# A change to a kernel

A Trainium2 kernel in raw Bass. Each change is traced through the code before it is run; then its result is given, and at the end why.

## The inputs

From the reference program:

~~~python
kernel_name = 'mk_flamingo_gated_d1_seqx_r4_e6f380'
~~~

The reference program's inputs, by name, type and shape:

~~~text
x: float32 [8, 512, 256]
ctx_1024: float32 [8, 512, 256]
g_xattn: float32 [1]
g_ffn: float32 [1]
L0_xattn_igate_w: float32 [8, 768]
L0_xattn_igate_b: float32 [8]
L0_xattn_fgate_w: float32 [8, 768]
L0_xattn_fgate_b: float32 [8]
L0_xattn_ln_scale: float32 [256]
L0_ffn_w1: float32 [8, 704, 256]
L0_ffn_w2: float32 [8, 256, 704]
L0_ffn_w3: float32 [8, 704, 256]
L0_ffn_new_w1: float32 [1, 704, 256]
L0_ffn_new_w2: float32 [1, 256, 704]
L0_ffn_new_w3: float32 [1, 704, 256]
L0_ffn_gate_weight: float32 [8, 256]
L0_ffn_new_gate_weight: float32 [1, 256]
L0_ffn_gate_bias: float32 [1]
~~~

## The kernel

This version passes the check below. Parts that the changes do not touch are left out, as marked.

~~~python
from contextlib import ExitStack
import concourse.bass as bass
from concourse import mybir
ALU = mybir.AluOpType
ACT = mybir.ActivationFunctionType
AX = mybir.AxisListType
F32 = mybir.dt.float32
BF16 = mybir.dt.bfloat16
I32 = mybir.dt.int32
U32 = mybir.dt.uint32
P = 128
NB, S, D, NH = 8, 512, 256, 8
DH = D // NH
DV = DH + 1
NC = S // P
NT = NB * NC
BH = NB * NH
TOK = NB * S
NE, HID, TOPK = 9, 704, 2
KD = D // P
HG = 4
NM = 6
HREM = HID - 5 * P
W13 = KD * 2 * HID
W2C = NM * D
WE = W13 + W2C
WALL = NE * WE
WCH = WALL // NT
SLOT = 256
FULL, HALF = 32, 8
GRP = FULL // HALF + 1
STEPS = FULL + HALF
NQ = 2 * FULL + HALF
W3 = 3
NAHEAD = 3
YW = D + 16
SKIP = 8192.0
LN_EPS, N_EPS, TOP_EPS = 1e-5, 1e-6, 1e-20
SCALE = float(1.0 / DH ** 0.5)
NEG = -1e30
def build(nc, x, kv, wgate, fib, lnrow, gsc, wroute, rbias, wts, out):
    with ExitStack() as ctx:
        def sb(name, shape, dt=F32):
            return ctx.enter_context(nc.sbuf_tensor(name, shape, dt))
        def sem(name):
            return ctx.enter_context(nc.semaphore(name))
        def dram(name, shape, dt):
            return nc.dram_tensor(name, shape, dt, kind="Internal").ap()
        e_d = dram("e_d", [BH, S], F32); dec_d = dram("dec_d", [BH, NC], F32)
        a_d = dram("a_d", [2 * NB, 3, HG, S], BF16); m_d = dram("m_d", [2 * NB, HG, 3, S], BF16)
        w_d = dram("w_d", [P, 2, WALL], BF16)
        y_d = dram("y_d", [TOK, YW], F32)
        bank = ctx.enter_context(nc.psum_tensor("bank", [P, 8, 512], F32))
# ... lines 54 to 57 left out
        maskb = sb("maskb", [P, P], BF16); sel12 = sb("sel12", [12, HG])
        selt = sb("selt", [12, HG]);
        eps_c = sb("eps_c", [P, 1]); neps_c = sb("neps_c", [P, 1]); revj = sb("revj", [P, NE]); one_c = sb("one_c", [P, 1])
        ones_row = sb("ones_row", [P, S])
        wg = sb("wg", [P, 6, 2 * NH]); wwin = sb("wwin", [P, 4, 3 * BH]); fib_s = sb("fib_s", [1, P])
        lnr = sb("lnr", [P, D]); gs = sb("gs", [P, 2]); tg = sb("tg", [P, 2]); lsg = sb("lsg", [P, D])
        wr = sb("wr", [P, KD, NE]); rb = sb("rb", [P, NE])
        col = sb("col", [P, NT, 2 * NH]); dec = sb("dec", [P, NB, 2, NC])
        h = sb("h", [P, NC, D])
        xc = [sb(f"xc{w}", [P, NC, D]) for w in range(2)]; st2 = sb("st2", [P, NC, 6]); st3 = sb("st3", [P, NC, 6])
        mv = sb("mv", [P, NC, 2, 2]); lv = sb("lv", [P, NC, 2]); rs = sb("rs", [P, NC, 2]); nb = sb("nb", [P, NC, 2])
        x2 = sb("x2", [P, NC, D]); y = sb("y", [P, NC, D])
        yT = [sb(f"yT{w}", [P, KD, P]) for w in range(2)]; lg = sb("lg", [P, NT, NE])
        attn_ctx = ExitStack()
        def attn(name, shape, dt=F32):
            return attn_ctx.enter_context(nc.sbuf_tensor(name, shape, dt))
        qT = attn("qT", [P, NB, NC, D]); kT = attn("kT", [P, NB, NC, D])
        vb = [attn(f"vb{w}", [P, NC, NH * DV]) for w in range(2)]; qE = [attn(f"qE{w}", [P, D]) for w in range(2)]
        asb = [attn(f"asb{w}", [24, 2, S], BF16) for w in range(2)]; mx = [attn(f"mx{w}", [24, 2, HG, S], BF16) for w in range(2)]
        vp = [attn(f"vp{w}", [P, 2, NH, DV], BF16) for w in range(2)]
        kw = [attn(f"kw{w}", [P, D]) for w in range(2)]; St = [attn(f"St{w}", [P, 2, HG * DV]) for w in range(2)]
        n1 = attn("n1", [P, NH]); n2 = attn("n2", [P, NH]); n3 = attn("n3", [P, NH])
        wst = [attn(f"wst{w}", [P, WCH]) for w in range(2)]
        whl = [attn(f"whl{w}", [P, 2, WCH], BF16) for w in range(2)]
        late_ctx = ExitStack()
        def late(name, shape, dt=F32):
            return late_ctx.enter_context(nc.sbuf_tensor(name, shape, dt))
        Dm = [[late(f"Dm{w}{g}", [P, 512]) for g in range(2)] for w in range(2)]
        Cm = [[late(f"Cm{w}{g}", [P, 512]) for g in range(2)] for w in range(2)]
        Ch = [late(f"Ch{k}", [P, 512], BF16) for k in range(4)]; Cl = [late(f"Cl{k}", [P, 512], BF16) for k in range(4)]
        EB = [late(f"EB{w}", [P, 2, S]) for w in range(2)]
# ... lines 89 to 93 left out
        def early(name, shape, dt=F32):
            return early_ctx.enter_context(nc.sbuf_tensor(name, shape, dt))
        xa = [early(f"xa{n}", [P, NC, D]) for n in range(NB)]
        qn = [(x2, y)[u // NC][:, u % NC, :] for u in range(8)]
        stA = early("stA", [P, NT, 6]); mvA = early("mvA", [P, NT, 2]); lvA = early("lvA", [P, NT]); rsA = early("rsA", [P, NT])
        early_ctx.close()
        gw = early("gw", [BH, S]); gn = early("gn", [BH, S])
        g1 = early("g1", [BH, S]); g2 = early("g2", [BH, S]); g3 = early("g3", [BH, S])
        ga = early("ga", [BH, S]); gm = early("gm", [BH, S]); lf = early("lf", [BH, S]); cs = early("cs", [BH, S])
        r1 = early("r1", [BH, S]); r2 = early("r2", [BH, S])
        early_ctx.close()
        attn_ctx.close()
        s_iota = sem("s_iota"); s_const = sem("s_const"); s_small = sem("s_small"); s_tanh = sem("s_tanh")
        s_wz = sem("s_wz"); s_mz = sem("s_mz"); s_sel = sem("s_sel"); s_wwin = sem("s_wwin"); s_lsg = sem("s_lsg")
        a_x = [sem(f"a_x{n}") for n in range(NB)]; a_k = [sem(f"a_k{n}") for n in range(NB)]
        a_st = sem("a_st"); a_mv = sem("a_mv"); a_lv = sem("a_lv"); a_rs = sem("a_rs"); a_q = sem("a_q")
        a_tr = sem("a_tr"); a_qt = sem("a_qt"); a_gp = sem("a_gp")
        g_act = sem("g_act"); g_pl = sem("g_pl"); g_dve = sem("g_dve"); g_am = sem("g_am"); g_col = sem("g_col")
        g_dec = sem("g_dec"); g_e = sem("g_e"); s_dec = sem("s_dec"); g_cols = sem("g_cols")
        b_kv = [sem(f"b_kv{w}") for w in range(2)]
        b_am = [sem(f"b_am{w}") for w in range(2)]; b_e = [sem(f"b_e{w}") for w in range(2)]; b_qe = sem("b_qe")
        b_dl = sem("b_dl"); b_s = sem("b_s"); b_D = sem("b_D"); b_C = sem("b_C")
        b_kw = sem("b_kw"); b_uz = sem("b_uz"); b_st = sem("b_st")
        b_h = sem("b_h"); b_n = sem("b_n"); b_ho = sem("b_ho")
        b_Ch = sem("b_Ch"); b_Cl = sem("b_Cl"); b_vh = sem("b_vh"); b_vl = sem("b_vl")
        w_in = [sem(f"w_in{w}") for w in range(2)]; w_hi = sem("w_hi"); w_lo = sem("w_lo")
# ... lines 120 to 124 left out
        def fence(eng):
            eng.sem_inc(s_pace, 1)
        def ge(eng, sem, val):
            if isinstance(val, int):
                if val > 0:
                    eng.wait_ge(sem, val)
                return
            eng.wait_ge(sem, val)
            if eng.engine in (nc.sync.engine, nc.gpsimd.engine):
                fence(eng)
# ... lines 135 to 138 left out
        yv = y_d[:, 0:D].rearrange("(t p) d -> p t d", p=P)
        def consts_pool(pool):
            nc.gpsimd.iota(rowj[:, :], [[1, P]], base=0, channel_multiplier=0,
                           allow_small_or_imprecise_dtypes=True).then_inc(s_iota, 1)
            nc.gpsimd.iota(pcol[:, :], [[1, 1]], base=0, channel_multiplier=1,
                           allow_small_or_imprecise_dtypes=True).then_inc(s_iota, 1)
            nc.gpsimd.iota(tokp1[:, :], [[P, NT]], base=1, channel_multiplier=1,
                           allow_small_or_imprecise_dtypes=True).then_inc(s_iota, 1)
            nc.gpsimd.iota(pairj[:, :].rearrange("p (g j) -> p g j", j=2), [[1, HALF // 2], [0, 2]], base=FULL,
                           channel_multiplier=0, allow_small_or_imprecise_dtypes=True).then_inc(s_iota, 1)
            nc.gpsimd.memset(wwin[:, :, :], 0.0).then_inc(s_wz, 1)
            for w in range(2):
                nc.gpsimd.memset(mx[w][:, :, :, :], 0.0).then_inc(s_mz, 1)
                nc.gpsimd.memset(asb[w][:, :, :], 1.0).then_inc(s_mz, 1)
        NCONST = 13
        def consts_dve(dve):
            nc.vector.memset(eps_c[:, :], LN_EPS).then_inc(s_const, 1)
            nc.vector.memset(one_c[:, :], 1.0).then_inc(s_const, 1)
            nc.vector.memset(ones_row[:, :], 1.0).then_inc(s_const, 1)
            nc.vector.memset(onesb[:, :], 1.0).then_inc(s_const, 1)
            dve.wait_ge(s_iota, 4)
            nc.vector.tensor_copy(rowjb[:, :], rowj[:, :]).then_inc(s_const, 1)
            nc.vector.tensor_scalar(identf[:, :], rowj[:, :], pcol[:, 0:1], None, ALU.is_equal).then_inc(s_const, 1)
            nc.vector.tensor_scalar(identb[:, :], rowj[:, :], pcol[:, 0:1], None, ALU.is_equal).then_inc(s_const, 1)
            nc.vector.tensor_scalar(upperb[:, :], rowj[:, :], pcol[:, 0:1], None, ALU.is_gt).then_inc(s_const, 1)
            nc.vector.tensor_scalar(maskb[:, :], rowj[:, :], pcol[:, 0:1], NEG, ALU.is_lt, ALU.mult).then_inc(s_const, 1)
            dve.wait_ge(s_const, 9)
            nc.vector.tensor_tensor(selt[:, :], identf[0:12, 0:4], identf[0:12, 4:8], ALU.add).then_inc(s_const, 1)
            dve.wait_ge(s_const, 10)
            nc.vector.tensor_tensor(sel12[:, :], selt[:, :], identf[0:12, 8:12], ALU.add).then_inc(s_const, 1)
            nc.vector.memset(neps_c[:, :], N_EPS).then_inc(s_const, 1)
            nc.vector.tensor_scalar(revj[:, :], rowj[:, 0:NE], -1.0, 16.0, ALU.mult, ALU.add).then_inc(s_const, 1)
        def wwin_dve(dve):
            dve.wait_ge(s_small, 16 * 6)
            dve.wait_ge(s_wz, 1)
            for n, i in enumerate((1, 0)):
                dst = wwin[:, :, BH * (n + 1):BH * (n + 1) + NH]
                gate = wg[:, :, i * NH:(i + 1) * NH]
                nc.vector.tensor_copy(dst[:, 0:2, :], gate[:, 0:2, :]).then_inc(s_wwin, 1)
                nc.vector.tensor_tensor(dst[:, 2:4, :], gate[:, 2:4, :], gate[:, 4:6, :], ALU.add).then_inc(s_wwin, 1)
        def mx_act(act, w):
            act.wait_ge(s_mz, 2 * w + 1)
            nc.scalar.copy(mx[w][0:12, :, :, :], sel12[:, :].unsqueeze(1).unsqueeze(3).to_broadcast([12, 2, HG, S])).then_inc(s_sel, 1)
        def lsg_dve(dve):
            dve.wait_ge(s_tanh, 1)
            nc.vector.tensor_scalar(lsg[:, :], lnr[:, :], tg[:, 0:1], None, ALU.mult).then_inc(s_lsg, 1)
        def consts_act(act):
            act.wait_ge(s_small, 16 * 6)
            nc.scalar.activation(tg[:, :], gs[:, :], ACT.Tanh).then_inc(s_tanh, 1)
        def a_x_sync(sp, n):
            sp.dma_start(xa[n][:, :, :], x_v[:, n * NC:(n + 1) * NC, :]).then_inc(a_x[n], 16)
        def a_k_sync(sp, n):
            sp.dma_start(kT[:, n, :, :], k_v[:, n * NC:(n + 1) * NC, 0:D]).then_inc(a_k[n], 16)
        def a_stats_dve(dve, n):
            ge(dve, a_x[n], 16)
            for c in range(NC):
                nc.vector.bn_stats(stA[:, n * NC + c, :], xa[n][:, c, :]).then_inc(a_st, 1)
            ge(dve, a_st, n * NC + NC)
            for c in range(NC):
                nc.vector.bn_aggr(mvA[:, n * NC + c, :], stA[:, n * NC + c, :]).then_inc(a_mv, 1)
        def a_qn_dve(dve, n):
            ge(dve, a_rs, n + 1)
            ge(dve, a_tr, n * 2 - 2)
            for c in range(NC):
                t = n * NC + c
                nc.vector.tensor_scalar(qn[(n % 2) * NC + c][:, :], xa[n][:, c, :], mvA[:, t, 0:1], rsA[:, t:t + 1],
                                        ALU.subtract, ALU.mult).then_inc(a_q, 1)
        def a_norm_act(act, n):
            ts = slice(n * NC, (n + 1) * NC)
            ge(act, a_mv, n * NC + NC)
            nc.scalar.activation(lvA[:, ts], mvA[:, ts, 1], ACT.Ln, bias=eps_c[:, 0:1]).then_inc(a_lv, 1)
            ge(act, a_lv, n + 1)
            nc.scalar.activation(rsA[:, ts], lvA[:, ts], ACT.Exp, scale=-0.5).then_inc(a_rs, 1)
        def a_qt_act(act, n):
            for v in range(2):
                ge(act, a_tr, n * 2 + (v + 1))
                nc.scalar.copy(qT[:, n, 2 * v:2 * v + 2, :].rearrange("p c d -> p (c d)"),
                               bank[:, 2 * (n % 2) + v, :]).then_inc(a_qt, 1)
        GATES = bank[:, 4, :]
        def a_pe_bias(pe):
            pe.wait_ge(s_small, 16 * 6)
            nc.tensor.matmul(GATES, fib_s[0:1, :], ones_row[0:1, :], start=True, stop=False)
        def a_pe_gates(pe, n):
            o = BH - n * NH
            ge(pe, a_k[n], 16)
            for k in range(KD):
                nc.tensor.matmul(GATES, wwin[:, KD + k, o:o + P], kT[:, n, :, k * P:(k + 1) * P], start=False, stop=False)
            ge(pe, a_qt, n * 2 + 2)
            for k in range(KD):
                mm = nc.tensor.matmul(GATES, wwin[:, k, o:o + P], qT[:, n, :, k * P:(k + 1) * P], start=False,
                                      stop=(n == NB - 1 and k == KD - 1))
            mm.then_inc(a_gp, 1)
        def a_pe_turn(pe, n):
            for v in range(2):
                ge(pe, a_q, n * NC + (2 * v + 2))
                ge(pe, a_qt, n * 2 + (v - 3))
                for j in range(2):
                    for k in range(KD):
                        mm = nc.tensor.transpose(bank[:, 2 * (n % 2) + v, (2 * j + k) * P:(2 * j + k + 1) * P],
                                                 qn[(n % 2) * NC + 2 * v + j][:, k * P:(k + 1) * P], identf[:, :])
                mm.then_inc(a_tr, 1)
        def ends(t):
            return t[:, :].rearrange("p (c s) -> p c s", c=NC)[:, :, P - 1:P]
# ... lines 242 to 265 left out
                else:
                    nc.scalar.activation(dst, src, ACT.Identity, bias=neps_c[:, 0:1]).then_inc(g_cols, 1)
        def g_pe_all(pe):
            pe.wait_ge(g_act, 7)
            for k, src in enumerate((gw, gn)):
                for c in range(NC):
                    mm = nc.tensor.transpose(bank[:, 2 + k, c * BH:(c + 1) * BH], src[:, c * P:(c + 1) * P],
                                             identf[0:BH, 0:BH])
            mm.then_inc(g_col, 1)
            pe.wait_ge(b_uz, 1)
            b_s_pe(pe, 0)
            pe.wait_ge(s_sel, 2)
            b_dl_pe(pe, 0)
            pe.wait_ge(g_cols, 2)
        def g_dvef(dve):
            V = nc.vector
            dve.wait_ge(g_act, 3)
            V.scalar_tensor_tensor(lf[:, :], GATES[0:BH, :], 0.0, g3[:, :], ALU.min, ALU.subtract).then_inc(g_dve, 1)
            dve.wait_ge(g_dve, 1)
            V.tensor_tensor_scan(cs[:, :], ones_row[0:BH, :], lf[:, :], 0.0, ALU.mult, ALU.add).then_inc(g_dve, 1)
            dve.wait_ge(g_dve, 2)
            V.tensor_tensor(ga[:, :], GATES[BH:2 * BH, :], cs[:, :], ALU.subtract).then_inc(g_dve, 1)
            dve.wait_ge(g_dve, 3)
            V.tensor_tensor_scan(gm[:, :], ga[:, :], ga[:, :], -3e38, ALU.max, ALU.max).then_inc(g_dve, 1)
            dve.wait_ge(g_dve, 4)
            c4 = lambda t: t[:, :].rearrange("p (c s) -> p c s", c=NC)
            m_end = ends(gm)
            me = c4(gm)[:, :, P - 1]
            V.memset(gd[:, 0:1], 0.0).then_inc(g_dve, 1)
            V.tensor_tensor(gd[:, 1:NC], me[:, 0:NC - 1], me[:, 1:NC], ALU.subtract).then_inc(g_dve, 1)
            V.tensor_scalar(mp[0][:, :], gm[:, :], -1.0, None, ALU.mult).then_inc(g_dve, 1)
            V.memset(g2[:, 0:P], 0.0).then_inc(g_dve, 1)
            V.memset(bank[:, 4:6, UO:UO + HG * DV], 0.0).then_inc(b_uz, 1)
            V.tensor_tensor(c4(g2)[:, 1:NC, :], m_end[:, 0:NC - 1, :].to_broadcast([BH, NC - 1, P]), c4(gm)[:, 1:NC, :],
                            ALU.subtract).then_inc(g_dve, 1)
            V.tensor_tensor(c4(g1), c4(ga), m_end.to_broadcast([BH, NC, P]), ALU.subtract).then_inc(g_dve, 1)
            V.tensor_tensor(g3[:, :], cs[:, :], gm[:, :], ALU.add).then_inc(g_dve, 1)
            dve.wait_ge(g_dve, 7)
            V.scalar_tensor_tensor(r2[:, :], gm[:, :], -1.0, mp[0][:, :], ALU.mult, ALU.subtract).then_inc(g_dve, 1)
            dve.wait_ge(g_dve, 12)
            V.tensor_copy(mp[1][:, :], r2[:, :]).then_inc(g_dve, 1)
            dve.wait_ge(g_dve, 13)
            V.tensor_tensor(mp[2][:, :], r2[:, :], mp[1][:, :], ALU.subtract).then_inc(g_dve, 1)
        def g_pool(pool):
            G = nc.gpsimd
            pool.wait_ge(g_dve, 3)
            G.tensor_copy(ap[0][:, :], ga[:, :]).then_inc(g_pl, 1)
            pool.wait_ge(g_pl, 1)
            G.tensor_tensor(r1[:, :], ga[:, :], ap[0][:, :], ALU.subtract).then_inc(g_pl, 1)
            pool.wait_ge(g_pl, 2)
            G.tensor_copy(ap[1][:, :], r1[:, :]).then_inc(g_pl, 1)
            pool.wait_ge(g_pl, 3)
            G.tensor_tensor(ap[2][:, :], r1[:, :], ap[1][:, :], ALU.subtract).then_inc(g_pl, 1)
        def g_sync(sp):
            for k in range(3):
                sp.wait_ge(g_pl, (1, 3, 4)[k])
                sp.dma_start(a_d[:, k, :, :], ap[k][:, :]).then_inc(g_am, 16)
                sp.wait_ge(g_dve, (7, 13, 14)[k])
                sp.dma_start(m_d[:, :, k, :], mp[k][:, :]).then_inc(g_am, 16)
                if k == 0:
                    sp.wait_ge(g_act, 4)
                    sp.dma_start(dec_d, gdx[:, :]).then_inc(g_dec, 16)
                    sp.wait_ge(g_act, 5)
                    sp.dma_start(e_d, gE[:, :]).then_inc(g_e, 16)
        def g_e_sync(sp):
            sp.wait_ge(g_dec, 16)
            for j in range(HG):
                src = dec_d.rearrange("(b g j) c -> j b g c", g=2, j=HG)[j:j + 1]
                sp.dma_start(dec[DH * j:DH * (j + 1), :, :, :], src.to_broadcast([DH, NB, 2, NC])).then_inc(s_dec, 16)
            sp.wait_ge(g_e, 16)
        UO = 2 * P
        LG0 = 2 * P
        vv = lambda t: vb[t // NC % 2][:, t % NC, :]
        hp = bank[:, 2, 0:NH * DV].rearrange("p (g h e) -> p g h e", g=2, e=DV)
        states = lambda t: t // NC * 3 + min(t % NC, 3)
        def b_am_sync(sp, b):
            w = b % 2
            sp.dma_start(asb[w][0:12, :, :], a_d[2 * b:2 * b + 2].rearrange("g k j s -> (k j) g s")).then_inc(b_am[w], 16)
            for j in range(HG):
                sp.dma_start(mx[w][12 + 3 * j:15 + 3 * j, :, j, :], m_d[2 * b:2 * b + 2, j].rearrange("g k s -> k g s")).then_inc(b_am[w], 16)
        def b_sync(sp, b):
            w = b % 2
            ge(sp, b_dl, 2 * NC * (b - 1))
            b_am_sync(sp, b)
            ge(sp, b_h, NC * (b - 1))
            sp.dma_start(vb[w][:, :, :], v_v[:, b * NC:(b + 1) * NC, D:D + NH * DV]).then_inc(b_kv[w], 16)
        def b_e_sync(sp, b):
            ge(sp, b_qe, (b - 1) * 3)
            src = e_d.rearrange("(b g j) s -> b j g s", g=2, j=HG)[b:b + 1].rearrange("o j g s -> (o j) g s")
            for j in range(HG):
                sp.dma_start(EB[b % 2][DH * j:DH * (j + 1), :, :], src[j:j + 1].to_broadcast([DH, 2, S])).then_inc(b_e[b % 2], 16)
        PIECE = {}
# ... lines 358 to 360 left out
        def w_sync(sp, n):
            w = n % 2
            ge(sp, w_hi, n - 1)
            ge(sp, w_lo, n - 1)
            sp.dma_start(wst[w][:, :], wts[:, n * WCH:(n + 1) * WCH]).then_inc(w_in[w], 16)
        def w_hi_act(act, n):
            w = n % 2
            ge(act, w_in[w], 16 * (n // 2) + 16)
            ge(act, w_out[w], 16 * (n // 2))
            nc.scalar.copy(whl[w][:, 0, :], wst[w][:, :]).then_inc(w_hi, 1)
        def w_store(act, n):
            w = n % 2
            ge(act, w_lo, n + 1)
            ge(act, w_hi, n + 1)
            act.dma_start(w_d[:, :, n * WCH:(n + 1) * WCH], whl[w][:, :, :]).then_inc(w_out[w], 16)
        def w_pool(pool, n):
            w = n % 2
            ge(pool, w_hi, n + 1)
            ge(pool, w_out[w], 16 * (n // 2))
            third = WCH // 3
            for i in range(3):
                cols = slice(i * third, (i + 1) * third)
                ins = nc.gpsimd.tensor_tensor(whl[w][:, 1, cols], wst[w][:, cols], whl[w][:, 0, cols], ALU.subtract)
            ins.then_inc(w_lo, 1)
        def b_s_pe(pe, t):
            b, c = t // NC, t % NC
            ge(pe, b_C, 2 * t)
            ge(pe, b_st, states(max(t - 1, 0)))
            for g in range(2):
                for j in range(HG):
                    rows = slice(DH * j, DH * (j + 1))
                    mm = nc.tensor.matmul(bank[:, 4 + j, g * P:(g + 1) * P], kT[rows, b, c, g * P:(g + 1) * P],
                                          qT[rows, b, c, g * P:(g + 1) * P], start=True, stop=True)
            if t and c:
                u = t - 1
                ge(pe, b_kw, states(u) + 1)
                for g in range(2):
                    for j in range(HG):
                        hd = g * HG + j
                        mm = nc.tensor.matmul(bank[DH * j:DH * (j + 1), 4 + g, UO + DV * j:UO + DV * (j + 1)],
                                              kw[u % 2][:, DH * hd:DH * (hd + 1)], vv(u)[:, DV * hd:DV * (hd + 1)],
                                              start=True, stop=True)
            mm.then_inc(b_s, 1)
        def b_dl_pe(pe, t):
            b, c = t // NC, t % NC
            w = b % 2
            ge(pe, b_am[w], (b // 2 + 1) * 16 * (1 + HG))
            for g in range(2):
                ge(pe, b_D, 2 * t + g - 1)
                dl = bank[:, g, :]
                nc.tensor.matmul(dl, identb[:, :], maskb[:, :].unsqueeze(1).to_broadcast([P, HG, P]),
                                 start=True, stop=False)
                nc.tensor.matmul(dl, asb[w][:, g, c * P:(c + 1) * P], mx[w][:, g, :, c * P:(c + 1) * P],
                                 start=False, stop=True).then_inc(b_dl, 1)
        def b_pv_pe(pe, t):
            b, c = t // NC, t % NC
            ge(pe, b_ho, t)
            if c:
                ge(pe, b_st, b * 3 + c)
                ge(pe, b_qe, b * 3 + c)
                for g in range(2):
                    nc.tensor.matmul(hp[:, g, :, :].rearrange("p h e -> p (h e)"), qE[t % 2][:, g * P:(g + 1) * P],
                                     St[(c - 1) % 2][:, g, :], start=(g == 0), stop=False)
            ge(pe, b_kv[b % 2], b // 2 * 16 + 16)
            ge(pe, b_vl, t + 1)
            for g in range(2):
                ge(pe, b_Ch, 2 * t + g + 1)
                k = 2 * (t % 2) + g
                for j in range(HG):
                    o = hp[:, g, j, :]
                    hd = g * HG + j
                    nc.tensor.matmul(o, Ch[k][:, j * P:(j + 1) * P], vp[t % 2][:, 0, hd, :], start=(c == 0 and hd == 0), stop=False)
                    nc.tensor.matmul(o, Ch[k][:, j * P:(j + 1) * P], vp[t % 2][:, 1, hd, :], start=False, stop=False)
                ge(pe, b_Cl, 2 * t + g + 1)
                for j in range(HG):
                    mm = nc.tensor.matmul(hp[:, g, j, :], Cl[k][:, j * P:(j + 1) * P], vp[t % 2][:, 0, g * HG + j, :],
                                          start=False, stop=(g == 1 and j == HG - 1))
            mm.then_inc(b_h, 1)
        def b_exp_act(act, t):
            for g in range(2):
                ge(act, b_dl, 2 * t + g + 1)
                ge(act, b_C, 2 * t + g - 3)
                nc.scalar.activation(Dm[t % 2][g][:, :], bank[:, g, :], ACT.Exp).then_inc(b_D, 1)
        def b_ch_act(act, t):
            ge(act, b_h, t - 1)
            for g in range(2):
                ge(act, b_C, 2 * t + g + 1)
                nc.scalar.copy(Ch[2 * (t % 2) + g][:, :], Cm[t % 2][g][:, :]).then_inc(b_Ch, 1)
        def b_vh_act(act, t):
            b = t // NC
            ge(act, b_kv[b % 2], b // 2 * 16 + 16)
            ge(act, b_h, t - 1)
            nc.scalar.copy(vp[t % 2][:, 0, :, :].rearrange("p h e -> p (h e)"), vv(t)).then_inc(b_vh, 1)
        def b_v_pool(pool, t):
            ge(pool, b_vh, t + 1)
            v3 = vv(t).rearrange("p (h e) -> p h e", e=DV)
            nc.gpsimd.tensor_tensor(vp[t % 2][:, 1, :, :], v3, vp[t % 2][:, 0, :, :], ALU.subtract).then_inc(b_vl, 1)
        def b_kw_pool(pool, t):
            b, c = t // NC, t % NC
            if c < NC - 1:
                ge(pool, b_kv[b % 2], b // 2 * 16 + 16)
                ge(pool, b_s, t)
                vk = vv(t).rearrange("p (h e) -> p h e", e=DV)[:, :, 0:DH]
                nc.gpsimd.tensor_tensor(kw[t % 2][:, :].rearrange("p (h e) -> p h e", e=DH), vk,
                                        col[:, t, 0:NH].unsqueeze(2).to_broadcast([P, NH, DH]), ALU.mult).then_inc(b_kw, 1)
        def b_qe_pool(pool, t):
            b, c = t // NC, t % NC
            if c:
                ge(pool, b_e[b % 2], 16 * HG * (b // 2 + 1))
                ge(pool, b_h, t - 1)
                nc.gpsimd.tensor_tensor(qE[t % 2][:, :].rearrange("p (g s) -> p g s", g=2),
                                        qT[:, b, c, :].rearrange("p (g s) -> p g s", g=2),
                                        EB[b % 2][:, :, c * P:(c + 1) * P], ALU.mult).then_inc(b_qe, 1)
        def b_c_dve(dve, t):
            for g in range(2):
                ge(dve, b_D, 2 * t + g + 1)
                ge(dve, b_s, t + 1)
                ge(dve, b_Ch, 2 * t + g - 3)
                ge(dve, b_Cl, 2 * t + g - 3)
                by4 = lambda a: a.rearrange("p (j s) -> p j s", j=HG)
                nc.vector.scalar_tensor_tensor(by4(Cm[t % 2][g][:, :]), bank[:, 4:8, g * P:(g + 1) * P], SCALE,
                                               by4(Dm[t % 2][g][:, :]), ALU.mult, ALU.mult).then_inc(b_C, 1)
        def b_cl_dve(dve, t):
            ge(dve, b_h, t - 1)
            for g in range(2):
                k = 2 * (t % 2) + g
                ge(dve, b_Ch, 2 * t + g + 1)
                nc.vector.tensor_tensor(Cl[k][:, :], Cm[t % 2][g][:, :], Ch[k][:, :], ALU.subtract).then_inc(b_Cl, 1)
        def b_st_dve(dve, t):
            V = nc.vector
# ... lines 491 to 504 left out
        def b_h_dve(dve, t):
            V = nc.vector
# ... lines 507 to 509 left out
            x = hp[:, :, :, DH]
            V.scalar_tensor_tensor(byg(n1[:, :]), x, N_EPS, byg(col[:, t, NH:2 * NH]), ALU.subtract, ALU.max, reverse0=True).then_inc(b_n, 1)
            ge(dve, b_n, t * 3 + 1)
            V.scalar_tensor_tensor(byg(n2[:, :]), x, N_EPS, byg(n1[:, :]), ALU.add, ALU.max).then_inc(b_n, 1)
# ... lines 514 to 517 left out
            V.tensor_tensor(h[:, c, :].rearrange("p (g h e) -> p g h e", g=2, e=DH), hp[:, :, :, 0:DH],
                            byg(n3[:, :]).unsqueeze(3).to_broadcast([P, 2, HG, DH]), ALU.mult).then_inc(b_ho, 1)
        def c_sync(sp, b):
            w = b % 2
            ge(sp, c_x2, NC * (b - 1))
            sp.dma_start(xc[w][:, :, :], x_v[:, b * NC:(b + 1) * NC, :]).then_inc(c_x[w], 16)
        def c_x2_store(sp, t):
            ge(sp, c_x2, t + 1)
            sp.dma_start(ov[:, t, :], x2[:, t % NC, :]).then_inc(c_x2o[t % NC], 16)
        def c_y_store(sp, t):
            ge(sp, c_y, t + 1)
            sp.dma_start(yv[:, t, :], y[:, t % NC, :]).then_inc(c_yo[t % NC], 16)
        def c_sth_dve(dve, t):
            V = nc.vector
            c = t % NC
            ge(dve, b_ho, t + 1)
            V.bn_stats(st2[:, c, :], h[:, c, :]).then_inc(c_st2, 1)
            ge(dve, c_st2, t + 1)
            ge(dve, c_xn, t - 3)
            V.bn_aggr(mv[:, c, 0, :], st2[:, c, :]).then_inc(c_mv2, 1)
        def c_stx_dve(dve, t):
            V = nc.vector
            c = t % NC
            ge(dve, c_x2, t + 1)
            V.bn_stats(st3[:, c, :], x2[:, c, :]).then_inc(c_st3, 1)
            ge(dve, c_st3, t + 1)
            ge(dve, c_y, t - 3)
            V.bn_aggr(mv[:, (c + 2) % NC, 1, :], st3[:, c, :]).then_inc(c_mv3, 1)
        def c_nb_dve(dve, t):
            r = t % NC
            lo, hi = (0 if t < NT else 1), (2 if t >= 2 else 1)
            ge(dve, c_rs, t + 1)
            ge(dve, c_mv2, min(t + 1, NT))
            ge(dve, c_mv3, t - 1)
            ge(dve, c_xn, t - 3)
            ge(dve, c_y, t - 5)
            nc.vector.scalar_tensor_tensor(nb[:, r, lo:hi], mv[:, r, lo:hi, 0], -1.0, rs[:, r, lo:hi], ALU.mult, ALU.mult).then_inc(c_nb, 1)
        def c_hn_act(act, t):
            c = t % NC
            ge(act, c_nb, t + 1)
            ge(act, c_y, t - 3)
            ge(act, c_x2o[c], 16 * (t // NC))
            nc.scalar.activation(x2[:, c, :], h[:, c, :], ACT.Identity, bias=nb[:, c, 0:1], scale=rs[:, c, 0:1]).then_inc(c_xn, 1)
        def c_y_act(act, t):
            c = t % NC
            r = (c + 2) % NC
            ge(act, c_nb, t + 3)
            ge(act, c_yT, t - 3)
            ge(act, c_yo[c], 16 * (t // NC))
            nc.scalar.activation(y[:, c, :], x2[:, c, :], ACT.Identity, bias=nb[:, r, 1:2], scale=rs[:, r, 1:2]).then_inc(c_y, 1)
        def c_rs_act(act, t):
            r = t % NC
            lo, hi = (0 if t < NT else 1), (2 if t >= 2 else 1)
            ge(act, c_mv2, min(t + 1, NT))
            ge(act, c_mv3, t - 1)
            ge(act, c_xn, t - 3)
            ge(act, c_y, t - 5)
            nc.scalar.activation(lv[:, r, lo:hi], mv[:, r, lo:hi, 1], ACT.Ln, bias=eps_c[:, 0:1]).then_inc(c_lv, 1)
            ge(act, c_lv, t + 1)
            nc.scalar.activation(rs[:, r, lo:hi], lv[:, r, lo:hi], ACT.Exp, scale=-0.5).then_inc(c_rs, 1)
        def c_yc_act(act, t):
            ge(act, c_yT, t + 1)
            ge(act, c_lp, t - 1)
            nc.scalar.copy(yT[t % 2][:, :, :].rearrange("p k t -> p (k t)"), bank[:, 3, 0:KD * P]).then_inc(c_yc, 1)
        def c_lg_act(act, b):
            ge(act, c_lp, NC * (b + 1))
            nc.scalar.copy(lg[:, b * NC:(b + 1) * NC, :].rearrange("p c e -> p (c e)"),
                           bank[:, 3, LG0:LG0 + NC * NE]).then_inc(c_lg, 1)
        def c_pool(pool, t):
            G = nc.gpsimd
            b, c = t // NC, t % NC
            ge(pool, c_xn, t + 1)
            G.tensor_tensor(x2[:, c, :], x2[:, c, :], lsg[:, :], ALU.mult).then_inc(c_xa, 1)
            ge(pool, c_xa, t + 1)
            ge(pool, c_x[b % 2], 16 * (b // 2) + 16)
            G.tensor_tensor(x2[:, c, :], x2[:, c, :], xc[b % 2][:, c, :], ALU.add).then_inc(c_x2, 1)
        def c_T_pe(pe, t):
            ge(pe, c_y, t + 1)
            ge(pe, c_yc, t)
            for k in range(KD):
                mm = nc.tensor.transpose(bank[:, 3, k * P:(k + 1) * P], y[:, t % NC, k * P:(k + 1) * P], identf[:, :])
            mm.then_inc(c_yT, 1)
        def c_lg_pe(pe, t):
            b, c = t // NC, t % NC
            ge(pe, c_yc, t + 1)
            ge(pe, c_lg, b)
            for k in range(KD):
                mm = nc.tensor.matmul(bank[:, 3, LG0 + c * NE:LG0 + (c + 1) * NE], yT[t % 2][:, k, :], wr[:, k, :],
                                      start=(k == 0), stop=(k == KD - 1))
            mm.then_inc(c_lp, 1)
        def slot_pe(pe, t):
            if 0 <= t < NT:
                b_pv_pe(pe, t)
            if 1 <= t + 2 < NT:
                b_s_pe(pe, t + 2)
            if 1 <= t + 3 < NT:
                b_dl_pe(pe, t + 3)
            if 0 <= t - 5 < NT:
                c_lg_pe(pe, t - 5)
            if 0 <= t - 4 < NT:
                c_T_pe(pe, t - 4)
# ... lines 619 to 656 left out
        def slot_pool(pool, t):
            if 1 <= t + 2 < NT:
                b_kw_pool(pool, t + 2)
            if 0 <= t + 1 < NT:
                b_qe_pool(pool, t + 1)
            if 1 <= t + 1 < NT:
                b_v_pool(pool, t + 1)
            if 0 <= t - 1 < NT:
                c_pool(pool, t - 1)
            if t in PIECE:
                w_pool(pool, PIECE[t])
# ... lines 668 to 689 left out
        PI = sb("PI", [P, NE]); PX = sb("PX", [P, NE]); OI = sb("OI", [P, NE]); OX = sb("OX", [P, NE])
# ... lines 691 to 699 left out
        R_ = [sb(f"R{w}", [P, 2, NC, P], BF16) for w in range(2)]; Qe = [sb(f"Qe{w}", [P, 2, NC, NQ], BF16) for w in range(2)]
        Qv = [sb(f"Qv{w}", [P, 2, NC, 2, NQ], BF16) for w in range(2)]; T1 = sb("T1", [P, NQ])
        TG = sb("TG", [P, NQ], I32); TS = sb("TS", [P, NQ], I32); TE = sb("TE", [P, STEPS, NE]); tA = sb("tA", [P, NQ]); tB = sb("tB", [P, NQ])
# ... lines 703 to 706 left out
        PARTS = ((0, NT - 8), (NT - 8, NT))
        NTOP = 13
        def r_score_dve(dve, i):
            V = nc.vector
            a, z = PARTS[i]
            dve.wait_ge(c_lg, z // NC)
            V.tensor_tensor(zr[:, a:z, :], lg[:, a:z, :], rb[:, :].unsqueeze(1).to_broadcast([P, z - a, NE]), ALU.add).then_inc(r_act, 1)
        def r_score_act(act, i):
            a, z = PARTS[i]
            act.wait_ge(r_act, 2 * i + 1)
            nc.scalar.activation(er[:, a:z, :], zr[:, a:z, :], ACT.Exp, scale=-1.0).then_inc(r_act, 1)
        def r_choose_dve(dve, i):
            V = nc.vector
# ... lines 720 to 722 left out
            def step(ins):
                done[0] += 1
                ins.then_inc(r_top, 1)
                dve.wait_ge(r_top, done[0])
# ... lines 727 to 741 left out
        def r_dve(dve):
            V = nc.vector
            n = [0]
            def step(ins):
                n[0] += 1
                ins.then_inc(r_ch, 1)
                dve.wait_ge(r_ch, n[0])
# ... lines 749 to 823 left out
            V.tensor_tensor(TE[:, :, :], esm[:, :, :].rearrange("p g f -> p (g f)").unsqueeze(2).to_broadcast([P, STEPS, NE]),
                            rowj[:, 0:NE].unsqueeze(1).to_broadcast([P, STEPS, NE]), ALU.is_equal).then_inc(r_tab, 1)
        def instep(tab, half):
            t = tab[:, :].rearrange("p (g c) -> p g c", g=HALF)
            return t[:, :, 2 * (GRP - 1):2 * GRP - 1] if half else t[:, :, 0:2 * (GRP - 1)]
        def bypos(tab, half):
            t = tab[:, 2 * FULL:NQ] if half else tab[:, 0:2 * FULL]
            return t.rearrange("p (g c) -> p g c", g=HALF)
        def r_onehot_dve(dve, i):
            V = nc.vector
            w, t0 = i % 2, i * NC
            ge(dve, r_qv, i - 1)
            V.tensor_tensor(Qe[w][:, :, :, :], rowjb[:, 0:NQ].unsqueeze(1).unsqueeze(1).to_broadcast([P, 2, NC, NQ]),
                            qkb[:, :, t0:t0 + NC].unsqueeze(3).to_broadcast([P, 2, NC, NQ]), ALU.is_equal).then_inc(r_Q, 1)
            ge(dve, r_mm, i - 1)
            V.tensor_tensor(R_[w][:, :, :, :], rowjb[:, :].unsqueeze(1).unsqueeze(1).to_broadcast([P, 2, NC, P]),
                            rkb[:, :, t0:t0 + NC].unsqueeze(3).to_broadcast([P, 2, NC, P]), ALU.is_equal).then_inc(r_R, 1)
        def r_onehot_act(act, i):
            w, t0 = i % 2, i * NC
            ge(act, r_Q, i + 1)
            ge(act, r_mm, i - 1)
            nc.scalar.activation(Qv[w][:, :, :, 0, :].rearrange("p k t q -> p (k t) q"),
                                 Qe[w][:, :, :, :].rearrange("p k t q -> p (k t) q"), ACT.Identity, scale=tokp1[:, 0:1])
            for t in range(NC):
                ins = nc.scalar.activation(Qv[w][:, :, t, 1, :], Qe[w][:, :, t, :], ACT.Copy, scale=float(t0 + t))
            ins.then_inc(r_qv, 1)
        def r_onehot_pe(pe, i):
            w = i % 2
            ge(pe, r_R, i + 1)
            ge(pe, r_qv, i + 1)
            for k in range(2):
                for t in range(NC):
                    mm = nc.tensor.matmul(bank[:, 2, 0:2 * NQ], R_[w][:, k, t, :], Qv[w][:, k, t, :, :].rearrange("p v q -> p (v q)"),
                                          start=(i == 0 and k == 0 and t == 0), stop=(i == NB - 1 and k == 1 and t == NC - 1))
            mm.then_inc(r_mm, 1)
        def r_tab_dve(dve):
            V = nc.vector
# ... lines 861 to 887 left out
        def f_w1_sync(sp, s, w):
            e = sp.value_load(eoff[0:1, bass.ds(s, 1)], min_val=0, max_val=(NE - 1) * WE)
            ge(sp, f_l1, (s - 2) * NM)
            sp.dma_start(w13[w][:, :, :], w_d[:, :, bass.ds(e, W13)]).then_inc(f_w1[w], 16)
        def f_w2_sync(sp, s, w):
            e = sp.value_load(eoff[0:1, bass.ds(s, 1)], min_val=0, max_val=(NE - 1) * WE)
            ge(sp, f_y, s - 1)
            sp.dma_start(w2_[w][:, :, :], w_d[:, :, bass.ds(e + W13, W2C)]).then_inc(f_w2[w], 16)
        tiles = lambda s: 1 if s % GRP == GRP - 1 else 2
        column = lambda s: (s // GRP) * (2 * GRP - 1) + 2 * (s % GRP)
        def landed(s, w=None):
            return sum(16 * tiles(k) for k in range(s + 1) if w in (None, k % 2))
        def f_gather(pool, s):
            w = s % 2
            ge(pool, f_T, s - 1)
            ge(pool, f_cwt, s - 1)
            for j in range(tiles(s)):
                c0 = column(s) + j
                nc.gpsimd.indirect_dma_start(xg[w][:, j, :], None, y_d,
                                             bass.IndirectOffsetOnAxis(ap=TG[:, c0:c0 + 1], axis=0)).then_inc(f_xg[w], 16)
        def f_scatter(pool, s):
            w = s % 2
            ge(pool, f_out, landed(s - 1))
            ge(pool, f_res, s + 1)
            for j in range(tiles(s)):
                c0 = column(s) + j
                nc.gpsimd.indirect_dma_start(out, bass.IndirectOffsetOnAxis(ap=TS[:, c0:c0 + 1], axis=0),
                                             res[w][:, j, :], None, bounds_check=TOK - 1, oob_is_err=False,
                                             compute_op=ALU.add).then_inc(f_out, 16)
        XT = lambda w: bank[:, w, :].rearrange("p (k t) -> p k t", k=KD)
        def f_T_pe(pe, s):
            w = s % 2
            ge(pe, f_xg[w], landed(s, w))
            ge(pe, f_xl, s - 1)
            for j in range(tiles(s)):
                for k in range(KD):
                    mm = nc.tensor.transpose(XT(w)[:, k, j * P:(j + 1) * P], xg[w][:, j, k * P:(k + 1) * P], identf[:, :])
            mm.then_inc(f_T, 1)
        def products(dst, pairs):
            for n, (l, r) in enumerate(pairs):
                mm = nc.tensor.matmul(dst, l, r, start=(n == 0), stop=(n == len(pairs) - 1))
            return mm
        def f_l1_pe(pe, s):
# ... lines 931 to 935 left out
            for m in range(NM):
# ... lines 937 to 939 left out
                for q in range(2 if m < NM - 1 else 1):
                    pairs = []
                    for k in range(KD):
                        c0 = k * 2 * HID + (2 * m + q) * P
                        H_, L_ = wt[:, 0, c0:c0 + P], wt[:, 1, c0:c0 + P]
                        pairs += [(H_, xh[w][:, k, 0:N]), (H_, xl[w][:, k, 0:N]), (L_, xh[w][:, k, 0:N])]
                    mm = products(bank[:, bk, q * SLOT:q * SLOT + N], pairs)
                mm.then_inc(f_l1, 1)
        def f_l2_pe(pe, s):
            w = s % 2
# ... lines 950 to 953 left out
            for j in range(tiles(s)):
# ... lines 955 to 962 left out
                mm = products(bank[:, 6 + w, j * D:(j + 1) * D], pairs)
            mm.then_inc(f_y, 1)
        def f_x_act(act, s):
            w, N = s % 2, tiles(s) * P
            ge(act, f_T, s + 1)
            ge(act, f_l1, s * NM - NM)
            nc.scalar.copy(xh[w][:, :, 0:N], XT(w)[:, :, 0:N]).then_inc(f_xh, 1)
        def f_x_dve(dve, s):
            V = nc.vector
            w, nj = s % 2, tiles(s)
            N = nj * P
            ge(dve, f_xg[w], landed(s, w))
            ge(dve, f_cws, s - 1)
            V.tensor_tensor(cwt[w][:, 0:nj, :], xg[w][:, 0:nj, D:D + NE], TE[:, s:s + 1, :].to_broadcast([P, nj, NE]),
                            ALU.mult).then_inc(f_cwt, 1)
            ge(dve, f_xh, s + 1)
            ge(dve, f_l1, s * NM - NM)
            V.tensor_tensor(xl[w][:, :, 0:N], XT(w)[:, :, 0:N], xh[w][:, :, 0:N], ALU.subtract).then_inc(f_xl, 1)
        def f_h_act(act, s):
            w, N = s % 2, tiles(s) * P
            def hi(m):
                K = P if m < NM - 1 else HREM
                n = s * NM + m
                ge(act, f_hf, n + 1)
                if m == 0:
                    ge(act, f_y, s - 1)
                nc.scalar.copy(hh[w][0:K, m, 0:N], hf[m % 3][0:K, 0:N]).then_inc(f_hh, 1)
            for m in range(NM):
                K = P if m < NM - 1 else HREM
# ... lines 992 to 998 left out
        def f_h_dve(dve, s):
            V = nc.vector
            w, nj = s % 2, tiles(s)
            N = nj * P
            def lo(m):
                n = s * NM + m
                ge(dve, f_hh, n + 1)
                if m == 0:
                    ge(dve, f_y, s - 1)
                if m < NM - 1:
                    V.tensor_tensor(hl_[w][:, m, 0:N], hf[m % 3][:, 0:N], hh[w][:, m, 0:N], ALU.subtract).then_inc(f_hl, 1)
                else:
                    V.tensor_tensor(hh[w][HREM:P, m, 0:N], hf[m % 3][0:HREM, 0:N], hh[w][0:HREM, m, 0:N],
                                    ALU.subtract).then_inc(f_hl, 1)
# ... lines 1013 to 1029 left out
        def f_e_dve(dve, s):
            w = s % 2
            ge(dve, f_y, s + 1)
            ge(dve, f_cws, s + 1)
            ge(dve, f_out, landed(s - 2))
            for j in range(tiles(s)):
                ins = nc.vector.tensor_scalar(res[w][:, j, :], bank[:, 6 + w, j * D:(j + 1) * D], cws[w][:, j:j + 1], None,
                                              ALU.mult)
            ins.then_inc(f_res, 1)
        block = ctx.enter_context(nc.Block())
        @block.sync
        def _(sp):
# ... lines 1042 to 1059 left out
            sp.wait_ge(g_am, 16 * 6)
            sp.wait_ge(s_mz, 4)
            b_am_sync(sp, 0)
            g_e_sync(sp)
# ... lines 1064 to 1087 left out
        def _(act):
            act.wait_ge(s_const, NCONST)
            consts_act(act)
            nc.scalar.preload_act_table_set("natural_log_exp_and_others")
# ... lines 1092 to 1145 left out
        def _(pool):
            consts_pool(pool)
            pool.wait_ge(s_lsg, 1)
            for n in range(2):
                w_pool(pool, n)
# ... lines 1151 to 1171 left out
        def _(pe):
            pe.wait_ge(s_const, NCONST)
            a_pe_bias(pe)
            a_pe_turn(pe, 0)
            pe.wait_ge(s_wwin, 4)
            for n in range(NB):
                if n < NB - 1:
# ... lines 1179 to 1184 left out
            mb = Mb[:, :, :].rearrange("p e t -> p (e t)")
            nc.tensor.matmul(bank[:, 0, 0:NE * NT], upperb[:, :], mb, start=True, stop=True).then_inc(r_rk, 1)
            nc.tensor.matmul(bank[:, 1, 0:NE * NT], onesb[:, :], mb, start=True, stop=True).then_inc(r_rk, 1)
            for i in range(NB):
                r_onehot_pe(pe, i)
# ... lines 1190 to 1200 left out
_IN = ['x', 'kv', 'wgate', 'fib', 'lnrow', 'gsc', 'wroute', 'rbias', 'wts']
def layout(i):
# ... lines 1203 to 1211 left out
    fib = np.concatenate([np.tile(a['L0_xattn_fgate_b'], NB), np.tile(a['L0_xattn_igate_b'], NB)])[None]
    lnrow = np.tile(a['L0_xattn_ln_scale'][None], (P, 1))
    gsc = np.tile(np.stack([a['g_xattn'][0], a['g_ffn'][0]])[None], (P, 1))
    gate = np.concatenate([a['L0_ffn_gate_weight'], a['L0_ffn_new_gate_weight']], 0).T
    wroute = gate.reshape(KD, P, NE).transpose(1, 0, 2)
    rbias = np.tile(np.concatenate([np.zeros(NE - 1, np.float32), a['L0_ffn_gate_bias']])[None], (P, 1))
# ... lines 1218 to 1229 left out
def kernel(**inputs):
# ... lines 1231 to 1236 left out
    for name in _IN:
        v = made[name]
        arrays[f"in_{name}"] = v
        args.append(nc.dram_tensor(f"in_{name}", v.shape, _mybir.dt.from_np(v.dtype), kind="ExternalInput").ap())
    args.append(nc.dram_tensor("out_0", (TOK, D), _mybir.dt.float32, kind="ExternalOutput").ap())
# ... lines 1242 to 1245 left out
~~~

## The check

Each version is built for the chip and then run in the instruction-level simulator with its race detector on. The run must end, and the outputs must be finite and agree with the reference within bounds. A version can fail by a data race, a semaphore race, a deadlock, NaN or inf, wrong values, a read of memory that it has not written, or a refusal by the build. The simulator fills memory that was never written with NaN and refuses most reads of bytes that still belong to an earlier tile.

## Change 1, to the kernel above

~~~diff
--- before.py
+++ after.py
@@ -73,7 +73,7 @@
             return attn_ctx.enter_context(nc.sbuf_tensor(name, shape, dt))
         qT = attn("qT", [P, NB, NC, D]); kT = attn("kT", [P, NB, NC, D])
         vb = [attn(f"vb{w}", [P, NC, NH * DV]) for w in range(2)]; qE = [attn(f"qE{w}", [P, D]) for w in range(2)]
-        asb = [attn(f"asb{w}", [24, 2, S], BF16) for w in range(2)]; mx = [attn(f"mx{w}", [24, 2, HG, S], BF16) for w in range(2)]
+        asb = [attn(f"asb{w}", [96, 2, 2, S], BF16) for w in range(2)]; mx = [attn(f"mx{w}", [96, 2, HG, S], BF16) for w in range(2)]
         vp = [attn(f"vp{w}", [P, 2, NH, DV], BF16) for w in range(2)]
         kw = [attn(f"kw{w}", [P, D]) for w in range(2)]; St = [attn(f"St{w}", [P, 2, HG * DV]) for w in range(2)]
         n1 = attn("n1", [P, NH]); n2 = attn("n2", [P, NH]); n3 = attn("n3", [P, NH])
@@ -104,7 +104,7 @@
         early_ctx.close()
         attn_ctx.close()
         s_iota = sem("s_iota"); s_const = sem("s_const"); s_small = sem("s_small"); s_tanh = sem("s_tanh")
-        s_wz = sem("s_wz"); s_mz = sem("s_mz"); s_sel = sem("s_sel"); s_wwin = sem("s_wwin"); s_lsg = sem("s_lsg")
+        s_wz = sem("s_wz"); s_mz = sem("s_mz"); s_tri = sem("s_tri"); s_sel = sem("s_sel"); s_wwin = sem("s_wwin"); s_lsg = sem("s_lsg")
         a_x = [sem(f"a_x{n}") for n in range(NB)]; a_k = [sem(f"a_k{n}") for n in range(NB)]
         a_st = sem("a_st"); a_mv = sem("a_mv"); a_lv = sem("a_lv"); a_rs = sem("a_rs"); a_q = sem("a_q")
         a_tr = sem("a_tr"); a_qt = sem("a_qt"); a_gp = sem("a_gp")
@@ -148,8 +148,26 @@
                            channel_multiplier=0, allow_small_or_imprecise_dtypes=True).then_inc(s_iota, 1)
             nc.gpsimd.memset(wwin[:, :, :], 0.0).then_inc(s_wz, 1)
             for w in range(2):
-                nc.gpsimd.memset(mx[w][:, :, :, :], 0.0).then_inc(s_mz, 1)
-                nc.gpsimd.memset(asb[w][:, :, :], 1.0).then_inc(s_mz, 1)
+                nc.gpsimd.memset(mx[w][64:96, :, :, :], 0.0).then_inc(s_mz, 1)
+                nc.gpsimd.memset(asb[w][64:96, :, :, :], 1.0).then_inc(s_mz, 1)
+            for w in range(2):
+                nc.gpsimd.memset(asb[w][0:64, :, :, :], 0.0).then_inc(s_tri, 1)
+            pool.wait_ge(s_const, NCONST)
+            pool.wait_ge(s_tri, 2)
+            for w in range(2):
+                for u in range(2):
+                    half = asb[w][0:64, u, :, :].rearrange("p g (c v s) -> p (g c) v s", c=NC, v=2)[:, :, u, :]
+                    nc.gpsimd.tensor_copy(half, identb[0:64, 0:64].unsqueeze(1).to_broadcast([64, 2 * NC, 64])).then_inc(s_tri, 1)
+                nc.gpsimd.tensor_copy(mx[w][0:64, :, :, :].rearrange("p g j (c s) -> p (g j c) s", s=64),
+                                      maskb[0:64, 0:64].unsqueeze(1).to_broadcast([64, 4 * NC * HG, 64])).then_inc(s_tri, 1)
+            pool.wait_ge(s_tri, 8)
+            for w in range(2):
+                nc.gpsimd.memset(asb[w][0:1, :, :, :], 0.0).then_inc(s_tri, 1)
+                nc.gpsimd.memset(mx[w][0:1, :, :, :], NEG).then_inc(s_tri, 1)
+            pool.wait_ge(s_tri, 12)
+            for w in range(2):
+                first = asb[w][0:1, 0, :, :].rearrange("p g (c v s) -> p (g c) v s", c=NC, v=2)[:, :, 1, :]
+                nc.gpsimd.memset(first, 1.0).then_inc(s_tri, 1)
         NCONST = 13
         def consts_dve(dve):
             nc.vector.memset(eps_c[:, :], LN_EPS).then_inc(s_const, 1)
@@ -178,7 +196,7 @@
                 nc.vector.tensor_tensor(dst[:, 2:4, :], gate[:, 2:4, :], gate[:, 4:6, :], ALU.add).then_inc(s_wwin, 1)
         def mx_act(act, w):
             act.wait_ge(s_mz, 2 * w + 1)
-            nc.scalar.copy(mx[w][0:12, :, :, :], sel12[:, :].unsqueeze(1).unsqueeze(3).to_broadcast([12, 2, HG, S])).then_inc(s_sel, 1)
+            nc.scalar.copy(mx[w][64:76, :, :, :], sel12[:, :].unsqueeze(1).unsqueeze(3).to_broadcast([12, 2, HG, S])).then_inc(s_sel, 1)
         def lsg_dve(dve):
             dve.wait_ge(s_tanh, 1)
             nc.vector.tensor_scalar(lsg[:, :], lnr[:, :], tg[:, 0:1], None, ALU.mult).then_inc(s_lsg, 1)
@@ -275,6 +293,7 @@
             pe.wait_ge(b_uz, 1)
             b_s_pe(pe, 0)
             pe.wait_ge(s_sel, 2)
+            pe.wait_ge(s_tri, 14)
             b_dl_pe(pe, 0)
             pe.wait_ge(g_cols, 2)
         def g_dvef(dve):
@@ -340,9 +359,10 @@
         states = lambda t: t // NC * 3 + min(t % NC, 3)
         def b_am_sync(sp, b):
             w = b % 2
-            sp.dma_start(asb[w][0:12, :, :], a_d[2 * b:2 * b + 2].rearrange("g k j s -> (k j) g s")).then_inc(b_am[w], 16)
+            for u in range(2):
+                sp.dma_start(asb[w][64:76, u, :, :], a_d[2 * b:2 * b + 2].rearrange("g k j s -> (k j) g s")).then_inc(b_am[w], 16)
             for j in range(HG):
-                sp.dma_start(mx[w][12 + 3 * j:15 + 3 * j, :, j, :], m_d[2 * b:2 * b + 2, j].rearrange("g k s -> k g s")).then_inc(b_am[w], 16)
+                sp.dma_start(mx[w][76 + 3 * j:79 + 3 * j, :, j, :], m_d[2 * b:2 * b + 2, j].rearrange("g k s -> k g s")).then_inc(b_am[w], 16)
         def b_sync(sp, b):
             w = b % 2
             ge(sp, b_dl, 2 * NC * (b - 1))
@@ -404,14 +424,15 @@
         def b_dl_pe(pe, t):
             b, c = t // NC, t % NC
             w = b % 2
-            ge(pe, b_am[w], (b // 2 + 1) * 16 * (1 + HG))
+            ge(pe, b_am[w], (b // 2 + 1) * 16 * (2 + HG))
             for g in range(2):
                 ge(pe, b_D, 2 * t + g - 1)
-                dl = bank[:, g, :]
-                nc.tensor.matmul(dl, identb[:, :], maskb[:, :].unsqueeze(1).to_broadcast([P, HG, P]),
-                                 start=True, stop=False)
-                nc.tensor.matmul(dl, asb[w][:, g, c * P:(c + 1) * P], mx[w][:, g, :, c * P:(c + 1) * P],
-                                 start=False, stop=True).then_inc(b_dl, 1)
+                dl = bank[:, g, :].rearrange("p (j v s) -> p j v s", j=HG, v=2)
+                for u in range(2):
+                    s0 = c * P + 64 * u
+                    mm = nc.tensor.matmul(dl[:, :, u, :], asb[w][0:88, u, g, c * P:(c + 1) * P], mx[w][0:88, g, :, s0:s0 + 64],
+                                          start=True, stop=True)
+                mm.then_inc(b_dl, 1)
         def b_pv_pe(pe, t):
             b, c = t // NC, t % NC
             ge(pe, b_ho, t)
~~~

### Trace

1. Hunks in order.
- H1: `asb[w]` grows from [24,2,S] to [96,2,2,S] bf16, `mx[w]` from [24,2,HG,S] to [96,2,HG,S].
- H2: new semaphore `s_tri`.
- H3: `consts_pool` memsets only rows 64:96 under `s_mz`. It then builds rows 0:64 of `asb` and `mx` from `identb` and `maskb`, with waits on `s_const` 13 and `s_tri` 2, 8, 12.
- H4: `mx_act` writes `mx[w][64:76]`.
- H5: PE waits `s_tri` 14 before `b_dl_pe(pe, 0)`.
- H6: `b_am_sync` issues two DMAs into `asb[w][64:76, u]` and four into `mx[w][76+3j:79+3j]`.
- H7: `b_dl_pe` waits for 16·(2+HG) per batch and issues two K=88 matmuls per g into halves of banks 0 and 1.

2. Space. Per partition `mx` stays at 2·4·512·2 = 8 KiB. `asb` goes from 2 KiB to 4 KiB, so the two copies add 4 KiB. Lines 54-57, 89-93 and others with allocations are left out, so the total cannot be formed. This stays a residual risk.

3. `s_tri` counts. Two memsets bring it to 2. Three copies per w, six in all, bring it to 8. Four memsets bring it to 12, and two more to 14. Could a wait be met by different increments? Pool waits at 2, 8 and 12 with nothing later issued, so each value needs every earlier increment. PE's 14 is the total. Only Pool increments it. No ambiguity arises.

4. Does `pool.wait_ge(s_const, NCONST)` close a cycle? `consts_dve` needs only `s_iota` 4, and Pool issues the four iotas before the wait. `consts_dve` has 4+5+1+1+2 = 13 increments, matching NCONST. The DVE block is left out. The printed `act.wait_ge(s_const, NCONST)` and `pe.wait_ge(s_const, NCONST)` already gate most work on that value, and `s_wz` and `s_mz` are issued before the new wait. After `consts_pool`, Pool goes on to `s_lsg`, only later than before. No printed line makes a cycle.

5. Pool against Pool. The Trainium skill, GPSIMD Engine Reference, warns that consecutive Pool instructions are no barrier between cores, so each overlap needs a wait.
- `asb[0:64]` memset then identity copies: `wait_ge(s_tri, 2)`.
- Copies u=0 and u=1: different u slices, disjoint.
- `mx[0:64]` copy against the memset of `mx[64:96]`: disjoint partitions.
- Row 0 memsets over the copies: `wait_ge(s_tri, 8)`.
- `first` over the row 0 zero: `wait_ge(s_tri, 12)`.
- Reads of `identb` and `maskb`, written by DVE as increments 7 and 9: covered by `s_const` 13.

6. Other writers. `mx_act(w)` waits `s_mz` 2w+1; the order of `s_mz` increments (mx0, asb0, mx1, asb1) is unchanged, and its rows 64:76 lie inside the memset rows 64:96. Pool's later writes touch partitions 0:64 only, so ACT and Pool do not share bytes. SP waits `s_mz` 4 before `b_am_sync(sp, 0)`, and all later batches come after on the same queue. DMA rows: `asb` 64..75; `mx` j=0: 76:79, j=3: 85:88. All are at or above 64, disjoint from the rows Pool fills afterwards.

7. Who wrote rows 0:88 before PE reads them?
- `asb` 0:64: Pool, covered by `s_tri` 14.
- `asb` 64:76: DMA, `b_am`. Rows 76:88 are ones from the memset, ordered through SP's `s_mz` 4 and `b_am`.
- `mx` 0:64: the view "(g j c) s" with s=64 splits S into 8 pieces, 2·4·8 = 64 = `4 * NC * HG`, so every column is written.
- `mx` 64:76: ACT, `s_sel` 2. Rows 76:88: zeros plus DMA.
`b_dl_pe(pe, 0)` follows the wait, and `slot_pe` issues t≥1 later in PE's stream, behind the same wait. No unwritten byte is read.

8. `b_am` counts. Each call now issues 2+4 = 6 DMAs, 96. b=0: wait 96 on w=0; b=1: 96 on w=1; b=2: 192; b=7: 4·96 = 384 on w=1. Reuse is guarded by `ge(sp, b_dl, 2 * NC * (b - 1))`: for b=2 it is 8, after t=0..3 each gave two increments. `b_dl` still rises once per g, on the last matmul. The Trainium skill, TensorE page, states that matmuls complete in program order, so that increment also covers u=0. Any use of `b_am` in the omitted parts of the blocks is unseen.

9. Values. Out[p, j, s'] for half u is the sum over k of `asb[k,u,g,cP+p]`·`mx[k,g,j,s0+s']`. The old mask is NEG where s < p, from `maskb[p,s]`.
- Rows 64:88 reproduce the old 24-row product: a-pieces times `sel12`, ones times m-pieces, now at columns s0..s0+63. Both u copies hold the same `a_d` data.
- Rows 1..63: `asb[k,u,…,v=u,s]` is δ(k,s) and v≠u is 0; `mx[k,…,s']` is NEG where s' < k.
- u=0, p<64, p≥1: NEG where s' < p. Correct. p=0: row 0 has v=0 zero, so nothing is added; the old mask has no s < 0. Correct.
- u=0, p≥64: rows 1..63 give 0, row 0 gives 1·NEG for all s'. The old mask has s<64≤p, all NEG. Correct.
- u=1, p<64: all zero, and s≥64>p is unmasked. Correct.
- u=1, p=64+q: q≥1 gives NEG where s' < q, which is s < p. q=0: row 0 of u=1 is zero, nothing masked. Correct.
0·NEG is finite in bf16 and fp32, and at most one NEG is added per element, so Exp yields 0 there as before.

10. PSUM flags. Both halves go into bank g with `start=True, stop=True`. The Trainium skill, PSUM page, states that a first matmul clears the written-bits of the bank, not the data. The u=1 matmul thus leaves the u=0 columns intact, and no matmul accumulates onto them later. Together they cover j·128+{0..63} and j·128+{64..127}, the whole bank read by `b_exp_act`. Guard against ACT's read: `ge(pe, b_D, 2t+g-1)`. For t=1, g=0 it needs 1, the Exp of t=0, g=0; for t=31, g=1 it needs 62, the Exp of t=30, g=1.

11. Operand legality. Stationary is [88,128] bf16 and moving is [88,4,64] bf16, both from partition 0. The output is [128,4,64] fp32, 256 columns in one bank, in runs of 64. With K=88 both matmuls start at row 0, so there are no different row tiles. Pool operands are SBUF only and start at partitions 0 or 64; ACT starts its output at 64. The rearranges merge adjacent dims with compatible strides ((g c): 512 = 4·128; (g j c): contiguous). `identb` and `maskb` remain used elsewhere or here, and the removed mask matmul carried no wait or increment.

12. Weighing. No race, count mismatch, unwritten read or value change follows from the printed lines. The riskiest new access is PE reading Pool-built rows 0:64 of `asb` and `mx`, closed by `pe.wait_ge(s_tri, 14)`. The remaining risk is the 4 KiB growth against an unseen SBUF total, which would be a build refusal. The forecast is a pass.

Verdict before the run: it passes the check (chance of passing: 80 in 100).

### Result

The version failed with a data race.

~~~text
RaceCondition: Serialization hazard (Pool instruction with Q7 core 4 writing SBUF partitions 64-79 then Pool instruction with Q7 core 0 writing SBUF partitions 64-79): the earlier instruction is Pool instruction #10 and engine Pool is only synchronized with Pool instructions through #4 when the current instruction issues; two Q7 cores both reading, or both writing, the same 16 SBUF partitions at the same time can corrupt data and hang the Pool engine (seen on trn2 hardware). Make the Pool engine wait for the earlier instruction's completion before it issues the current one.
Earlier instruction:
I-7428 :  PL Memset out=[dt.float32@wwin_set:[[768, 128], [1, 768]]] mode=Const constant=0  update:S[s_wz]++1
Current instruction:
I-7429 :  PL Memset out=[dt.bfloat16@mx0_set+262144:[[4096, 32], [1, 4096]]] mode=Const constant=0  update:S[s_mz]++1
~~~

## Trying a fix

The earlier line is the `wwin` memset, Pool instruction #10, over 128 partitions from 0: Q7 core 4 writes 64-79. The current line is `memset(mx[w][64:96, ...])` for w=0. Cores count from its start, 64, so core 0 writes 64-79. Pool is synchronized only through #4, and no wait stands between; disjoint tensors do not help. The new start 64 set this off. The `asb[w][64:96]` memsets and w=1 make the same slip. The repair can wait or restore one core mapping. Memsets of all 96 rows from partition 0 keep core 4 on 64-79 throughout, so neither earlier nor later full-height Pool work needs a cross-core wait. Rows 0:64 are then written again, so `s_mz` 4 must precede the `asb` zeroing and `mx` copies.

~~~diff
--- before.py
+++ after.py
@@ -149,6 +149,7 @@
             nc.gpsimd.memset(wwin[:, :, :], 0.0).then_inc(s_wz, 1)
             for w in range(2):
-                nc.gpsimd.memset(mx[w][64:96, :, :, :], 0.0).then_inc(s_mz, 1)
-                nc.gpsimd.memset(asb[w][64:96, :, :, :], 1.0).then_inc(s_mz, 1)
+                nc.gpsimd.memset(mx[w][:, :, :, :], 0.0).then_inc(s_mz, 1)
+                nc.gpsimd.memset(asb[w][:, :, :, :], 1.0).then_inc(s_mz, 1)
+            pool.wait_ge(s_mz, 4)
             for w in range(2):
                 nc.gpsimd.memset(asb[w][0:64, :, :, :], 0.0).then_inc(s_tri, 1)
~~~

Every printed compute operand in `consts_pool` now starts at partition 0, so each block of 16 partitions keeps one core. `s_mz` still totals 4, all issued before the new wait, so it cannot deadlock, and the overwrites of rows 0:64 are ordered. ACT and DMA rows stay at 64 and above. Tensor sizes are unchanged by the repair. The main risk is a hidden fault: the larger `asb` shifts which later tensors reuse attention memory, and their waits are partly unseen. Chance of passing: 75 in 100.

The patched version passed the check.

The run confirms that the pair is gone and that no further fault shows in the simulator; the patched version was not run on a chip. The patch cures the fault: one core serves each group of 16 partitions throughout `consts_pool`. It gives up the memsets' restriction to rows 64:96, so rows 0:64 are filled and then overwritten, and `pool.wait_ge(s_mz, 4)` ends the overlap with the zeroing of `asb`. The mask rows and the two K=88 matmuls stay.

## Why change 1 failed

The deciding rule comes from the message: two Q7 cores must not both write, or both read, the same 16 partitions at once, even where the bytes are disjoint. Cores are counted from the operand's start partition.

In the original kernel the `wwin` memset also had no wait behind it. Its successors started at partition 0, so each partition group kept its core.

The message says corruption and hangs were seen on trn2. A chip was not run.

The trace in hindsight. Step 5 judged Pool pairs by overlapping bytes within one tensor: "so each overlap needs a wait". It never set the new `mx[w][64:96, :, :, :]` memset against its predecessor on the queue, the `wwin` memset, which writes the same partitions in another tensor.

Step 11 then accepted "Pool operands are SBUF only and start at partitions 0 or 64". The statement is true, but it did not ask which cores a start at 64 puts on those rows. The diff showed the start moving from 0 to 64, and `consts_pool` has no wait between `then_inc(s_wz, 1)` and the first `s_mz` memset. Step 12's conclusion that no race follows from the printed lines was therefore false, and the riskiest new access was not the PE read it named.

The counts in steps 3, 4, 8 and 10 and the mask algebra of step 9 hold on recount. The space risk of steps 2 and 12 did not materialise: the patched version has the same shapes and was built.

To carry over. When a change adds a Pool compute instruction or moves its start partition, compare it by partition group with the Pool compute instructions before and after it that no completion wait or explicit Pool drain separates from it, including those on other tensors. Where both write, or both read, the same group, either the same core serves that group in both, as with equal start partitions, or a completion wait or an explicit Pool drain must stand between them.
